# A change to a kernel

A Trainium2 kernel in raw Bass. Each change is traced through the code before it is run; then its result is given, and at the end why.

## The inputs

From the reference program:

~~~python
kernel_name = 'mk_seq_postln_d1_jaxref_r8_7a7bdb'
~~~

The reference program's inputs, by name, type and shape:

~~~text
L0_attn_x: float32 [4, 1024, 128]
L0_attn_time_decay: float32 [128]
L0_attn_time_first: float32 [128]
L0_attn_time_mix_k: float32 [1, 1, 128]
L0_attn_time_mix_v: float32 [1, 1, 128]
L0_attn_time_mix_r: float32 [1, 1, 128]
L0_attn_W_key: float32 [128, 128]
L0_attn_W_value: float32 [128, 128]
L0_attn_W_receptance: float32 [128, 128]
L0_attn_W_output: float32 [128, 128]
L0_ffn_centroids: float32 [8, 128]
L0_ffn_routing_bias: float32 [8]
L0_ffn_Wfc_r: float32 [8, 512, 128]
L0_ffn_Wproj_r: float32 [8, 128, 512]
L0_ffn_Wfc_sh: float32 [2, 512, 128]
L0_ffn_Wproj_sh: float32 [2, 128, 512]
~~~

## The kernel

This version passes the check below. Parts that the changes do not touch are left out, as marked.

~~~python
from contextlib import ExitStack
import numpy as np
import concourse.bass as bass
from concourse import mybir
ALU = mybir.AluOpType
ACT = mybir.ActivationFunctionType
AX_X = mybir.AxisListType.X
F32 = mybir.dt.float32
F16 = mybir.dt.float16
I32 = mybir.dt.int32
U32 = mybir.dt.uint32
P = 128
B, T, C = 4, 1024, 128
TOKENS = B * T
CH = 512
TILES = CH // P
CHUNKS = TOKENS // CH
HALVES = T // CH
NT = TOKENS // P
E = 8
NS = 2
TOP_K = 2
FF = 512
FC = FF // P
SF = NS * FC
UT = 256
UH = UT // P
CAP = TOKENS + UT
ROW = 2 * C + 2
# ... lines 30 to 35 stand in the diff
SX = 64.0
SH = 16.0
K_ID, K_I8, K_EB, K_EN, K_IU, K_END = np.cumsum([0, P, TILES * E, E, E, UNITS]).tolist()
class Chunk:
    def __init__(self, half, par):
        self.half, self.par, self.n = half, par, half * 2 + par
LAST0, LAST1 = (Chunk(CHUNKS // 2 - 1, i) for i in range(2))
def build(nc, xT, w_att, vecs, w_sh, w_rt, cent, bias, kf, kh, kid, out):
    ctx = ExitStack()
    with ctx:
        def sb(name, shape, dt=F32):
            return ctx.enter_context(nc.sbuf_tensor(name, shape, dt))
        def sem(name):
            return ctx.enter_context(nc.semaphore(name))
        sorted_x = nc.dram_tensor("sorted_x", (DUMP + UT, ROW), F16, kind="Internal").ap()
        routed_y = nc.dram_tensor("routed_y", (TOKENS * TOP_K, C), F32, kind="Internal").ap()
        consts = sb("consts", [P, K_END])
        half_consts = sb("half_consts", [P, 3 * P], F16)
        row_ids = sb("row_ids", [P, NT, TOP_K], I32)
        ident = consts[:, K_ID:K_ID + P]
        iota8 = consts[:, K_I8:K_I8 + TILES * E]
        iota_u = consts[:, K_IU:K_IU + UNITS]
        ident_h = half_consts[:, 0:P]
        before = half_consts[:, P:2 * P]
        ones_h = half_consts[:, 2 * P:3 * P]
        vec = sb("vec", [P, 5])
        att_raw = sb("att_raw", [P, 4, C])
        one_minus = sb("one_minus", [P, 3])
        att_w = sb("att_w", [P, 3, 2, C])
# ... lines 65 to 73 left out
        rt_w = sb("rt_w", [P, E, 2, 2 * FF], F16)
# ... lines 75 to 90 left out
        ln_m = sb("ln_m", [P, TILES])
# ... lines 92 to 95 left out
        var_e = sb("var_e", [P, TILES])
        half_bits = sb("half_bits", [P, TILES], I32)
        root = sb("root", [P, TILES])
        rs_a = sb("rs_a", [P, TILES])
        rs_b = sb("rs_b", [P, TILES])
        rstd = sb("rstd", [P, TILES])
        shift = sb("shift", [P, TILES])
        x1 = [sb(f"x1_{i}", [P, TILES, C]) for i in range(2)]
        base = sb("base", [P, NT, C])
# ... lines 105 to 112 left out
        top_f = sb("top_f", [P, TOP_K, TILES])
        hot = sb("hot", [P, TOP_K, TILES * E])
        chosen = sb("chosen", [P, TILES * E], F16)
        hot_s = sb("hot_s", [P, TOP_K, TILES * E])
        got = sb("got", [P, TOP_K, TILES])
# ... lines 118 to 121 left out
        mix = sb("mix", [P, TOP_K, NT])
        slot_e = sb("slot_e", [P, TILES * E])
        taken = sb("taken", [P, E])
        hot_r = sb("hot_r", [P, TOP_K, TILES * E])
        slot_f = sb("slot_f", [P, TOP_K, TILES])
        slot = [sb(f"slot{i}", [P, TOP_K, TILES], I32) for i in range(2)]
        cnt_f = sb("cnt_f", [P, E])
        cnt_i = sb("cnt_i", [P, E], I32)
        tile_i = sb("tile_i", [P, E], I32)
# ... lines 131 to 133 left out
        past = sb("past", [P, UNITS, E])
        past_c = sb("past_c", [P, UNITS, E])
        unit_e = sb("unit_e", [P, UNITS])
        unit_s = sb("unit_s", [P, UNITS])
        unit_j = sb("unit_j", [P, UNITS])
# ... lines 139 to 145 stand in the diff
        ys = [sb(f"ys{i}", [P, UH, C]) for i in range(RING)]
        unit_id = [sb(f"unit_id{i}", [P, UH], I32) for i in range(RING)]
        waiter = sb("waiter", [P, UH], I32)
        no_ids = sb("no_ids", [P, UH], I32)
# ... lines 150 to 156 stand in the diff
        ps = ctx.enter_context(nc.psum_tensor("ps", [P, 8, 512], F32))
        K, V, R, ATT = (ps[:, i, :] for i in range(4))
        HID = [hid[i // 2][:, i % 2 * CH:(i % 2 + 1) * CH] for i in range(4)]
        TR = ps[:, 4, :].bitcast(F16).rearrange("p (s n) -> p s n", s=2)
        FCB = [ps[:, 5 + i, :] for i in range(2)]
# ... lines 162 to 167 left out
        YU = [ps[:, 6 + i, 0:UH * C] for i in range(2)]
        consts_in = sem("consts_in")
        att_in = sem("att_in")
# ... lines 171 to 174 left out
        prep = sem("prep")
# ... lines 176 to 235 left out
        table_ready = sem("table_ready")
# ... lines 237 to 244 left out
        u_y = sem("u_y")
        u_ys = sem("u_ys")
        y_out = [sem(f"y_out{i}") for i in range(RING)]
        gapt_done = sem("gapt_done")
# ... lines 249 to 259 stand in the diff
        block = ctx.enter_context(nc.Block())
        out_v = out.rearrange("b (h t p) d -> (b h) p t d", p=P, t=TILES)
        yl_v = routed_y.rearrange("(c t p k) d -> c p t (k d)", p=P, t=TILES, k=TOP_K)
        @block.sync
        def _(sp):
            def load_chunk(c):
                first = isinstance(c.half, int) and c.half == 0
                if not first:
                    sp.wait_ge(att_ready, c.n - 1)
                src = xT[:, bass.ds(c.half, 1), c.par * CH:c.par * CH + CH + 1]
                sp.dma_start(xt[c.par][:, :], src.rearrange("p a n -> p (a n)")).then_inc(xt_in[c.par], 16)
                if not first:
                    sp.wait_ge(w_low, c.n - 1)
                sp.dma_start(stage[c.par][:, :],
                             w_rt[bass.ds(c.n, 1), :, :].rearrange("a p n -> (a p) n")).then_inc(stage_in[c.par], 16)
            sp.dma_start(att_raw[:, :, :], w_att).then_inc(att_in, 16)
            sp.dma_start(vec[:, :], vecs).then_inc(att_in, 16)
            load_chunk(Chunk(0, 0))
            sp.dma_start(consts[:, :], kf).then_inc(consts_in, 16)
            sp.dma_start(half_consts[:, :], kh).then_inc(consts_in, 16)
            sp.dma_start(row_ids[:, :, :], kid).then_inc(consts_in, 16)
            sp.dma_start(cent_raw[:, :], cent).then_inc(shared_in, 16)
            sp.dma_start(bias_row[:, :], bias).then_inc(shared_in, 16)
            sp.dma_start(sh_raw[:, :, :], w_sh).then_inc(shared_in, 16)
            load_chunk(Chunk(0, 1))
            sp.wait_ge(pad_made, 2)
            sp.dma_start(sorted_x[DUMP:DUMP + UT, :].rearrange("(j p) w -> p j w", p=P), pad[:, :, :]).then_inc(pads_out, 16)
            with sp.Fori(1, CHUNKS // 2) as h:
# ... lines 288 to 295 stand in the diff
                r = sp.value_load(unit_row[0:1, bass.ds(u, 1)], min_val=0, max_val=DUMP)
                if not (isinstance(g, int) and g == 0):
                    sp.wait_ge(u_turned, u - RING + 1)
                    sp.wait_ge(u_ids, u - RING + 1)
                sp.dma_start(xs[j][:, :, :], sorted_x[bass.ds(r, UT), :].rearrange("(j p) w -> p j w", p=P)).then_inc(xs_in[j], 16)
            sp.wait_ge(pads_out, 16 * (E + 1))
            for i in range(2):
                sp.wait_ge(scattered[i], CHUNKS // 2 * TILES * TOP_K * 16)
            sp.wait_ge(table_ready, 1)
            for j in range(RING):
                load_unit(j, 0, j)
            with sp.Fori(1, UNITS // RING) as g:
                for j in range(RING):
# ... lines 309 to 316 stand in the diff
            load_results(Chunk(0, 1))
            with sp.Fori(1, CHUNKS // 2) as h:
                load_results(Chunk(h, 0))
                load_results(Chunk(h, 1))
        @block.tensor
        def _(pe):
            def mix_x(c, i, bank, ready):
                nc.tensor.matmul(bank, att_w[:, i, 0, :], xt[c.par][:, 1:CH + 1], start=True, stop=False)
                nc.tensor.matmul(bank, att_w[:, i, 1, :], xt[c.par][:, 0:CH], start=False, stop=True).then_inc(ready, 1)
            def turn(c):
                pe.wait_ge(rows_done, c.n + 1)
                for s in range(2):
                    for t in range(TILES):
                        mm = nc.tensor.transpose(TR[:, s, t * P:(t + 1) * P], rows[c.par][:, t, s * C:(s + 1) * C], ident_h)
# ... lines 331 to 348 left out
            def shared_fc(c, f):
                n = c.n * SF + f
                if not (isinstance(n, int) and n < 2):
# ... lines 352 to 356 left out
            def shared_proj(c, f):
                if f == 0 and not (isinstance(c.n, int) and c.n == 0):
                    pe.wait_ge(base_done, c.n)
                pe.wait_ge(hid_done, c.n * SF + f + 1)
                for t in range(TILES):
                    mm = nc.tensor.matmul(Y[:, t * C:(t + 1) * C], HID[f % 4][:, t * P:(t + 1) * P], sh_raw[:, 1, f * P:(f + 1) * P],
                                          start=(f == 0 and t == 0), stop=(f == SF - 1), skip_group_check=True)
                mm.then_inc(proj_done, 1)
            def attend_out(c):
                pe.wait_ge(gated_done, c.n + 1)
                for t in range(TILES):
                    o = ATT[:, t * P:(t + 1) * P]
                    nc.tensor.matmul(o, gated[:, t * P:(t + 1) * P], att_raw[:, 3, :], start=(t == 0), stop=False, skip_group_check=True)
# ... lines 370 to 372 left out
            def step(c, q, n):
                if q is not None:
                    route(q)
                for f in range(SF + 1):
                    if q is not None and f < SF:
                        shared_fc(q, f)
                    if f == 1 and n is not None:
                        mix_k(n)
# ... lines 381 to 387 stand in the diff
                if n is not None:
                    mix_x(n, 1, V, v_ready)
                if c is not None:
                    turn(c)
                if n is not None:
                    if q is not None:
                        pe.wait_ge(taken_done, q.n + 1)
                    mix_x(n, 2, R, r_ready)
            def mix_k(c):
                pe.wait_ge(xt_in[c.par], c.half * 16 + 16)
# ... lines 398 to 405 stand in the diff
            step(Chunk(0, 0), None, Chunk(0, 1))
            pe.wait_ge(prep, PREP_ALL)
            pe.wait_ge(shared_in, 48)
            step(Chunk(0, 1), Chunk(0, 0), Chunk(1, 0))
            with pe.Fori(1, CHUNKS // 2 - 1) as h:
                step(Chunk(h, 0), Chunk(h - 1, 1), Chunk(h, 1))
                step(Chunk(h, 1), Chunk(h, 0), Chunk(h + 1, 0))
            step(LAST0, Chunk(CHUNKS // 2 - 2, 1), LAST1)
            step(LAST1, LAST0, None)
            step(None, LAST1, None)
            def unit_turn(u, g, j):
                pe.wait_ge(xs_in[j], g * 16 + 16)
                if not (isinstance(u, int) and u < 2):
                    pe.wait_ge(u_xt, u - 1)
                for s in range(2):
                    for k in range(UH):
# ... lines 422 to 429 stand in the diff
                for f in range(FC):
                    if f % 2 == 0 and not (isinstance(u, int) and u < 2):
                        pe.wait_ge(u_hid, u * 2 - 3 + f // 2)
                    for i, (a, s) in enumerate(((0, 0), (0, 1), (1, 0))):
                        mm = nc.tensor.matmul(FCU[j % 2][:, f * UT:(f + 1) * UT], w[a][:, f * P:(f + 1) * P], x1t[j % 2][:, s, 0:UT],
                                              start=(f % 2 == 0 and i == 0), stop=(i == 2), skip_group_check=True)
                    if f % 2 == 1:
                        mm.then_inc(u_fc, 1)
            def unit_proj(u, j, e):
                w = [rt_w[:, bass.ds(e, 1), s, FF:2 * FF].rearrange("p a n -> p (a n)") for s in range(2)]
                if not (isinstance(u, int) and u < 2):
                    pe.wait_ge(u_ys, u - 1)
                for f in range(FC):
                    if f % 2 == 0:
                        pe.wait_ge(u_hidl, u * 2 + 1 + f // 2)
                    for k in range(UH):
                        h = [x[j % 2][:, f * UT + k * P:f * UT + (k + 1) * P] for x in (hid_h, hid_l)]
                        for i, (s, a) in enumerate(((0, 0), (0, 1), (1, 0))):
                            mm = nc.tensor.matmul(YU[j % 2][:, k * C:(k + 1) * C], h[s], w[a][:, f * P:(f + 1) * P],
                                                  start=(f == 0 and k == 0 and i == 0), stop=(f == FC - 1 and i == 2),
                                                  skip_group_check=True)
                mm.then_inc(u_y, 1)
            pe.wait_ge(base_done, CHUNKS)
            pe.wait_ge(taken_done, CHUNKS)
            pe.wait_ge(w_low, E)
            pe.wait_ge(table_ready, 1)
            first = experts_of(0)
            unit_turn(0, 0, 0)
            for j in range(RING - 1):
                unit_turn(j + 1, 0, j + 1)
                unit_fc(j, j, first[j])
# ... lines 461 to 476 stand in the diff
                act.wait_ge(diff_done, c.n * 2 + 2)
                nc.scalar.activation(relu[:, 0, :, :], diff[:, :, :], ACT.Relu).then_inc(relu_done, 1)
                nc.scalar.activation(relu[:, 1, :, :], diff[:, :, :], ACT.Relu, scale=-1.0).then_inc(relu_done, 1)
            def exps(c):
# ... lines 481 to 486 left out
            def high_weights(c):
                act.wait_ge(stage_in[c.par], c.half * 16 + 16)
                nc.scalar.activation(rt_w[:, bass.ds(c.n, 1), 0, :].rearrange("p a n -> p (a n)"), stage[c.par][:, :],
                                     ACT.Copy, scale=SW).then_inc(w_high, 1)
            def normalise(c):
                act.wait_ge(norm_done, c.n * 2 + 2)
                for t in range(TILES):
                    nc.scalar.activation(x1[c.par][:, t, :], ATT[:, t * P:(t + 1) * P], ACT.Identity,
                                         bias=shift[:, t:t + 1], scale=rstd[:, t:t + 1]).then_inc(x1_done, 1)
# ... lines 496 to 501 left out
            def shared_gelu(c, f):
                n = c.n * SF + f
                act.wait_ge(fc_ready, n + 1)
                if not (isinstance(n, int) and n < 4):
                    act.wait_ge(proj_done, n - 3)
                nc.scalar.activation(HID[f % 4], FCB[f % 2], ACT.Gelu, scale=1.0 / (SW * SX)).then_inc(hid_done, 1)
            def step(c, q, n):
                if q is not None:
# ... lines 510 to 512 left out
                if c is not None:
                    high_weights(c)
                if q is not None:
                    for f in range(2, SF - 1):
                        shared_gelu(q, f)
                if n is not None:
                    relus(n)
                if q is not None:
                    shared_gelu(q, SF - 1)
                if c is not None:
                    normalise(c)
                if n is not None:
                    exps(n)
                if c is not None:
                    copy_turned(c)
                if n is not None:
                    gates(n)
            act.wait_ge(att_in, 32)
            nc.scalar.activation(decay[:, :], vec[:, 0:1], ACT.Exp).then_inc(decay_done, 1)
# ... lines 532 to 536 left out
            with act.Fori(1, CHUNKS // 2 - 1) as h:
                step(Chunk(h, 0), Chunk(h - 1, 1), Chunk(h, 1))
                step(Chunk(h, 1), Chunk(h, 0), Chunk(h + 1, 0))
            step(LAST0, Chunk(CHUNKS // 2 - 2, 1), LAST1)
            step(LAST1, LAST0, None)
            step(None, LAST1, None)
            act.wait_ge(gap_done, CHUNKS)
            nc.scalar.activation(gap_e[:, :], gap[:, :], ACT.Exp, scale=-1.0).then_inc(gapt_done, 1)
            def unit_xt(u, j):
                act.wait_ge(u_turned, u + 1)
                if not (isinstance(u, int) and u < 2):
                    act.wait_ge(u_fc, u * 2 - 2)
                nc.scalar.activation(x1t[j % 2][:, :, 0:UT], TRU[j % 2], ACT.Copy).then_inc(u_xt, 1)
            def unit_gelu(u, j):
                for h in range(2):
                    part = slice(h * 2 * UT, (h + 1) * 2 * UT)
                    act.wait_ge(u_fc, u * 2 + 1 + h)
                    if not (isinstance(u, int) and u < 2):
                        act.wait_ge(u_hidl, u * 2 - 3 + h)
                    nc.scalar.activation(hid[j % 2][:, part], FCU[j % 2][:, part], ACT.Gelu, scale=1.0 / (SW * SX)).then_inc(u_hid, 1)
            def unit_y(u, g, j):
                act.wait_ge(u_y, u + 1)
                if not (isinstance(g, int) and g == 0):
                    act.wait_ge(y_out[j], g * (16 * UH))
                nc.scalar.activation(ys[j][:, :, :], YU[j % 2], ACT.Copy, scale=1.0 / (SW * SH)).then_inc(u_ys, 1)
            act.wait_ge(hid_done, CHUNKS * SF)
            act.wait_ge(proj_done, CHUNKS * SF)
# ... lines 564 to 569 left out
            with act.Fori(1, UNITS // RING) as g:
                for j in range(RING):
                    u = g * RING + j
                    unit_xt(u, j)
                    unit_gelu(u - 1, (j - 1) % RING)
                    unit_y(u - 2, g - 1 if j < 2 else g, (j - 2) % RING)
# ... lines 576 to 581 stand in the diff
                    act.wait_ge(stored[c.par], c.half * 16)
                for t in range(TILES):
                    nc.scalar.activation(fin[c.par][:, t, :], acc2[c.par][:, t, :], ACT.Identity,
# ... lines 585 to 595 stand in the diff
        def _(dve):
            v = nc.vector
            def per_tile(x):
                return x.rearrange("p (t e) -> p t e", e=E)
            def scan_max(c):
                S = state[c.par]
                if c.par == 1:
                    dve.wait_ge(q_done, c.n)
                    v.tensor_copy(S[:, :, 0:1], state[0][:, :, CH:CH + 1]).then_inc(carried, 1)
                    dve.wait_ge(carried, c.half + 1)
                dve.wait_ge(k_ready, c.n + 1)
                v.tensor_tensor_scan(S[:, 0, 1:CH + 1], w_row[:, :], K, S[:, 0, 0:1], ALU.add, ALU.max).then_inc(o_done, 1)
                dve.wait_ge(o_done, c.n + 1)
                v.scalar_tensor_tensor(out=diff[:, 0, :], in0=S[:, 0, 0:CH], scalar=neg_w[:, 0:1], in1=K,
                                       op0=ALU.add, op1=ALU.subtract).then_inc(diff_done, 1)
                v.scalar_tensor_tensor(out=diff[:, 1, :], in0=K, scalar=vec[:, 1:2], in1=S[:, 0, 0:CH],
                                       op0=ALU.add, op1=ALU.subtract).then_inc(diff_done, 1)
# ... lines 613 to 618 left out
            def scan_p(c):
                S = state[c.par]
                dve.wait_ge(b2v_done, c.n + 1)
                v.tensor_tensor_scan(S[:, 1, 1:CH + 1], expd[:, 1, 0, :], b2v[:, :], S[:, 1, 0:1], ALU.mult, ALU.add).then_inc(p_done, 1)
            def scan_q(c):
                S = state[c.par]
                v.tensor_tensor_scan(S[:, 2, 1:CH + 1], expd[:, 1, 0, :], expd[:, 0, 0, :], S[:, 2, 0:1], ALU.mult, ALU.add).then_inc(q_done, 1)
            def denominators(c):
# ... lines 627 to 629 left out
                v.tensor_tensor(den[:, :], aq[:, :], expd[:, 1, 1, :], ALU.add).then_inc(den_done, 1)
            def invert(c):
                dve.wait_ge(gate_done, c.n + 1)
                dve.wait_ge(den_done, c.n + 1)
                v.scalar_tensor_tensor(out=both[:, :], in0=exp_r[:, :], scalar=1.0, in1=den[:, :],
                                       op0=ALU.add, op1=ALU.mult).then_inc(both_done, 1)
                dve.wait_ge(both_done, c.n + 1)
                v.reciprocal(inverse[:, :], both[:, :]).then_inc(inverse_done, 1)
# ... lines 638 to 641 left out
            def stats(c, src, eps, bst_s, mv_s, var_s):
# ... lines 643 to 646 left out
                v.tensor_tensor(ln_s[:, :], bst[:, :, 2], bst[:, :, 5], ALU.add).then_inc(mv_s, 1)
                v.tensor_tensor(ln_m[:, :], bst[:, :, 1], bst[:, :, 4], ALU.add).then_inc(mv_s, 1)
# ... lines 649 to 651 left out
                v.tensor_scalar(ln_e[:, :], ln_s[:, :], 1.0 / C, eps, ALU.mult, ALU.add).then_inc(mv_s, 1)
                dve.wait_ge(mv_s, c.n * 5 + 5)
                v.scalar_tensor_tensor(out=var_e[:, :], in0=ln_q[:, :], scalar=0.25, in1=ln_e[:, :],
                                       op0=ALU.mult, op1=ALU.add).then_inc(var_s, 1)
                dve.wait_ge(var_s, c.n + 1)
            def rsqrt(c, rs_s, norm_s):
                done = [0]
                def link(ins):
                    ins.then_inc(rs_s, 1)
                    done[0] += 1
                    dve.wait_ge(rs_s, c.n * (2 + 3 * NEWTON - 1) + done[0])
                link(v.tensor_scalar(half_bits[:, :], var_e[:, :].bitcast(I32), 1, None, ALU.logical_shift_right))
                link(v.tensor_scalar(root[:, :].bitcast(I32), half_bits[:, :], -1.0, float(0x5f3759df), ALU.mult, ALU.add))
                for i in range(NEWTON):
                    link(v.tensor_tensor(rs_a[:, :], root[:, :], root[:, :], ALU.mult))
                    link(v.scalar_tensor_tensor(out=rs_b[:, :], in0=rs_a[:, :], scalar=-0.5, in1=var_e[:, :],
                                                op0=ALU.mult, op1=ALU.mult))
                    last = v.scalar_tensor_tensor(out=rstd[:, :] if i == NEWTON - 1 else root[:, :], in0=rs_b[:, :], scalar=1.5,
                                                  in1=root[:, :], op0=ALU.add, op1=ALU.mult)
                    if i < NEWTON - 1:
                        link(last)
                last.then_inc(norm_s, 1)
                dve.wait_ge(norm_s, c.n * 2 + 1)
                v.scalar_tensor_tensor(out=shift[:, :], in0=ln_m[:, :], scalar=-0.5, in1=rstd[:, :],
                                       op0=ALU.mult, op1=ALU.mult).then_inc(norm_s, 1)
# ... lines 677 to 679 left out
            def split_rows(c):
                dve.wait_ge(x1_done, c.n * TILES + TILES)
                if not (isinstance(c.half, int) and c.half == 0):
                    dve.wait_ge(scattered[c.par], c.half * (TILES * TOP_K * 16))
                x = x1[c.par][:, :, :]
                v.tensor_scalar(rows[c.par][:, :, 0:C], x, SX, None, ALU.mult).then_inc(high_done, 1)
                dve.wait_ge(high_done, c.n + 1)
                v.scalar_tensor_tensor(out=rows[c.par][:, :, C:2 * C], in0=x, scalar=SX, in1=rows[c.par][:, :, 0:C],
                                       op0=ALU.mult, op1=ALU.subtract).then_inc(rows_done, 1)
            def take_logits(c):
                dve.wait_ge(logit_ready, c.n + 1)
                v.tensor_scalar(logits[:, 0, :], LOGIT, 1.0 / (SW * SX), None, ALU.mult).then_inc(logits_done, 1)
                v.scalar_tensor_tensor(out=logits[:, 1, :], in0=LOGIT, scalar=1.0 / (SW * SX), in1=bias_row[:, :],
                                       op0=ALU.mult, op1=ALU.add).then_inc(logits_done, 1)
            def choose(c):
                dve.wait_ge(expl_done, c.n + 1)
                v.tensor_scalar(exps_1[:, :, :], exps_l[:, :, :], 1.0, None, ALU.add).then_inc(exp1_done, 1)
                dve.wait_ge(exp1_done, c.n + 1)
                v.reciprocal(scores[:, :, :], exps_1[:, :, :]).then_inc(scores_done, 1)
# ... lines 699 to 703 left out
            def choose_index(c):
# ... lines 705 to 707 left out
                v.tensor_copy(top_f[:, :, :].rearrange("p k t -> p t k"), top_i[:, :, 0:TOP_K]).then_inc(topf_done, 1)
                dve.wait_ge(topf_done, c.n + 1)
                for k in range(TOP_K):
                    v.tensor_tensor(per_tile(hot[:, k, :]), per_tile(iota8),
                                    top_f[:, k, :].unsqueeze(2).to_broadcast([P, TILES, E]), ALU.is_equal).then_inc(hot_done, 1)
                dve.wait_ge(hot_done, c.n * 2 + 2)
                v.tensor_tensor(chosen[:, :], hot[:, 0, :], hot[:, 1, :], ALU.add).then_inc(chosen_done, 1)
            def gaps(c):
                v.tensor_tensor(hot_s[:, :, :], hot[:, :, :],
                                scores[:, 0:1, :].to_broadcast([P, TOP_K, TILES * E]), ALU.mult).then_inc(hots_done, 1)
                dve.wait_ge(hots_done, c.n + 1)
                v.tensor_reduce(got[:, :, :], hot_s[:, :, :].rearrange("p k (t e) -> p k t e", e=E), AX_X, ALU.add).then_inc(got_done, 1)
                dve.wait_ge(got_done, c.n + 1)
                v.tensor_tensor(gap[:, bass.ds(c.n * TILES, TILES)], got[:, 0, :], got[:, 1, :], ALU.subtract).then_inc(gap_done, 1)
            def slots(c):
                dve.wait_ge(rank_ready, c.n + 1)
                if not (isinstance(c.n, int) and c.n == 0):
                    dve.wait_ge(taken_done, c.n)
                v.tensor_tensor(per_tile(slot_e[:, :]), per_tile(RANK), taken[:, :].unsqueeze(1).to_broadcast([P, TILES, E]),
                                ALU.add).then_inc(slote_done, 1)
                dve.wait_ge(slote_done, c.n + 1)
                v.tensor_tensor(taken[:, :], TOTAL, taken[:, :], ALU.add).then_inc(taken_done, 1)
                v.tensor_tensor(hot_r[:, :, :], hot[:, :, :],
                                slot_e[:, :].unsqueeze(1).to_broadcast([P, TOP_K, TILES * E]), ALU.mult).then_inc(hotr_done, 1)
                dve.wait_ge(hotr_done, c.n + 1)
                v.tensor_reduce(slot_f[:, :, :], hot_r[:, :, :].rearrange("p k (t e) -> p k t e", e=E), AX_X, ALU.add).then_inc(slotf_done, 1)
                dve.wait_ge(slotf_done, c.n + 1)
                v.tensor_copy(slot[c.par][:, :, :], slot_f[:, :, :]).then_inc(slot_done, 1)
            def low_weights(c):
                high, low = (rt_w[:, bass.ds(c.n, 1), s, :].rearrange("p a n -> p (a n)") for s in range(2))
# ... lines 738 to 740 left out
            def add_shared(c):
                dve.wait_ge(proj_done, c.n * SF + SF)
                v.scalar_tensor_tensor(out=base[:, bass.ds(c.n * TILES, TILES), :], in0=Y.rearrange("p (t d) -> p t d", d=C),
                                       scalar=0.5, in1=x1[c.par][:, :, :],
                                       op0=ALU.mult, op1=ALU.add).then_inc(base_done, 1)
            def step(c, q, n):
                if c is not None:
                    values(c)
                if q is not None:
                    take_logits(q)
                if c is not None:
                    scan_p(c)
                if q is not None:
                    choose(q)
                if c is not None:
                    scan_q(c)
                if q is not None:
                    choose_max(q)
                if c is not None:
                    denominators(c)
                if q is not None:
                    choose_index(q)
                if c is not None:
                    invert(c)
                    gated_out(c)
                if n is not None:
                    scan_max(n)
                if q is not None:
                    slots(q)
                if c is not None:
                    norm_stats(c)
                    rsqrt(c, rs_step, norm_done)
                if q is not None:
                    gaps(q)
                if c is not None:
                    low_weights(c)
                    split_rows(c)
                if q is not None and c is None:
                    units_table()
                if q is not None:
                    add_shared(q)
            def units_table():
                tab = [0]
                def link(ins):
                    ins.then_inc(table, 1)
                    tab[0] += 1
                    dve.wait_ge(table, tab[0])
                dve.wait_ge(taken_done, CHUNKS)
                v.tensor_copy(end_row[:, :], taken[:, :]).then_inc(ends_ready, 1)
                link(v.tensor_tensor(cnt_f[:, :], taken[:, :], consts[:, K_EN:K_EN + E], ALU.add))
                link(v.tensor_copy(cnt_i[:, :], cnt_f[:, :]))
                link(v.tensor_scalar(tile_i[:, :], cnt_i[:, :], UT.bit_length() - 1, None, ALU.logical_shift_right))
                link(v.tensor_copy(tile_f[:, :], tile_i[:, :]))
                link(v.tensor_tensor_scan(cum[:, :], ones8[:, :], tile_f[:, :], 0.0, ALU.mult, ALU.add))
                cum_b = cum[:, :].unsqueeze(1).to_broadcast([P, UNITS, E])
                link(v.tensor_tensor(past[:, :, :], iota_u.unsqueeze(2).to_broadcast([P, UNITS, E]), cum_b, ALU.is_ge))
                link(v.tensor_reduce(unit_e[:, :], past[:, :, :], AX_X, ALU.add))
                link(v.tensor_tensor(past_c[:, :, :], past[:, :, :], cum_b, ALU.mult))
                link(v.tensor_reduce(unit_s[:, :], past_c[:, :, :], AX_X, ALU.max))
                link(v.tensor_tensor(unit_j[:, :], iota_u, unit_s[:, :], ALU.subtract))
                link(v.tensor_scalar(unit_r[:, :], unit_e[:, :], float(CAP), None, ALU.mult))
# ... lines 802 to 822 stand in the diff
            counted(v.tensor_scalar(w_row[:, :], w_row[:, :], neg_w[:, 0:1], None, ALU.add))
            dve.wait_ge(prep, count[0])
            scan_max(Chunk(0, 0))
            step(Chunk(0, 0), None, Chunk(0, 1))
            dve.wait_ge(consts_in, 48)
            dve.wait_ge(shared_in, 48)
            counted(v.tensor_copy(taken[:, :], consts[:, K_EB:K_EB + E]))
            counted(v.tensor_scalar(cent_w[:, 0, :], cent_raw[:, :], SW, None, ALU.mult))
            counted(v.tensor_scalar(sh_w[:, 0, :], sh_raw[:, 0, :], SW, None, ALU.mult))
            dve.wait_ge(prep, count[0])
            counted(v.scalar_tensor_tensor(out=cent_w[:, 1, :], in0=cent_raw[:, :], scalar=SW, in1=cent_w[:, 0, :],
                                           op0=ALU.mult, op1=ALU.subtract))
            counted(v.scalar_tensor_tensor(out=sh_w[:, 1, :], in0=sh_raw[:, 0, :], scalar=SW, in1=sh_w[:, 0, :],
                                           op0=ALU.mult, op1=ALU.subtract))
            assert count[0] == PREP_ALL, count[0]
            step(Chunk(0, 1), Chunk(0, 0), Chunk(1, 0))
            with dve.Fori(1, CHUNKS // 2 - 1) as h:
                step(Chunk(h, 0), Chunk(h - 1, 1), Chunk(h, 1))
                step(Chunk(h, 1), Chunk(h, 0), Chunk(h + 1, 0))
            step(LAST0, Chunk(CHUNKS // 2 - 2, 1), LAST1)
            step(LAST1, LAST0, None)
            step(None, LAST1, None)
            dve.wait_ge(gapt_done, 1)
            v.tensor_scalar(gap_1[:, :], gap_e[:, :], 1.0, None, ALU.add).then_inc(mix_step, 1)
            dve.wait_ge(mix_step, 1)
            v.reciprocal(gap_r[:, :], gap_1[:, :]).then_inc(mix_step, 1)
            dve.wait_ge(mix_step, 2)
            v.tensor_scalar(mix[:, 0, :], gap_r[:, :], 0.5, None, ALU.mult).then_inc(mix_done, 1)
            v.tensor_scalar(mix[:, 1, :], gap_r[:, :], -0.5, 0.5, ALU.mult, ALU.add).then_inc(mix_done, 1)
            def unit_split(u, j):
                for h in range(2):
                    part = slice(h * 2 * UT, (h + 1) * 2 * UT)
                    dve.wait_ge(u_hid, u * 2 + 1 + h)
                    if h == 0 and not (isinstance(u, int) and u < 2):
# ... lines 857 to 861 left out
            for j in range(RING):
                unit_split(j, j)
            with dve.Fori(1, UNITS // RING) as g:
                for j in range(RING):
# ... lines 866 to 892 stand in the diff
            def numerator_a(c):
                pool.wait_ge(p_done, c.n + 1)
                pool.wait_ge(exp_out, c.n + 1)
                g_.tensor_tensor(ap_[:, :], expd[:, 0, 1, :], state[c.par][:, 1, 0:CH], ALU.mult).then_inc(ap_done, 1)
            def numerator_b(c):
                pool.wait_ge(ap_done, c.n + 1)
                pool.wait_ge(bv_done, c.n + 1)
                g_.tensor_tensor(num[:, :], ap_[:, :], bv[:, :], ALU.add).then_inc(num_done, 1)
            def result_rows(c, k):
                if k == 0:
                    pool.wait_ge(rows_done, c.n + 1)
                    pool.wait_ge(slot_done, c.n + 1)
                    if not (isinstance(c.half, int) and c.half == 0):
                        pool.wait_ge(scattered[c.par], c.half * (TILES * TOP_K * 16))
                else:
                    pool.wait_ge(scattered[c.par], c.half * (TILES * TOP_K * 16) + TILES * 16)
                g_.tensor_copy(rows[c.par][:, :, 2 * C:ROW].bitcast(I32),
                               row_ids[:, bass.ds(c.n * TILES, TILES), k:k + 1]).then_inc(ids_done, 1)
                pool.wait_ge(ids_done, c.n * 2 + k + 1)
            def scatter(c, k):
                for t in range(TILES):
                    g_.indirect_dma_start(sorted_x, bass.IndirectOffsetOnAxis(ap=slot[c.par][:, k, t:t + 1].bitcast(U32), axis=0),
                                          rows[c.par][:, t, :], None).then_inc(scattered[c.par], 16)
            def step(c, q):
                if c is not None:
                    numerator_a(c)
                    numerator_b(c)
                if q is not None:
                    for k in range(TOP_K):
                        result_rows(q, k)
                        g_.tensor_tensor(waiter[:, :], no_ids[:, :], no_ids[:, :], ALU.add)
                        scatter(q, k)
            pool.wait_ge(consts_in, 48)
            g_.memset(no_ids[:, :], 0).then_inc(ids_made, 1)
            pool.wait_ge(ids_made, 1)
            g_.memset(pad[:, :, 0:2 * C], 0.0).then_inc(pad_made, 1)
            g_.memset(pad[:, :, 2 * C:ROW].bitcast(I32), TOKENS * TOP_K).then_inc(pad_made, 1)
            step(Chunk(0, 0), None)
            step(Chunk(0, 1), Chunk(0, 0))
            with pool.Fori(1, CHUNKS // 2) as h:
                step(Chunk(h, 0), Chunk(h - 1, 1))
                step(Chunk(h, 1), Chunk(h, 0))
            step(None, Chunk(CHUNKS // 2 - 1, 1))
            def unit_ids(u, g, j):
                pool.wait_ge(xs_in[j], g * 16 + 16)
                if not (isinstance(g, int) and g == 0):
                    pool.wait_ge(y_out[j], g * (16 * UH))
                g_.tensor_tensor(unit_id[j][:, :], xs[j][:, :, 2 * C:ROW].bitcast(I32).rearrange("p k a -> p (k a)"),
                                 no_ids[:, :], ALU.add).then_inc(u_ids, 1)
            def put_results(j):
                for k in range(UH):
                    g_.indirect_dma_start(routed_y, bass.IndirectOffsetOnAxis(ap=unit_id[j][:, k:k + 1].bitcast(U32), axis=0),
                                          ys[j][:, k, :], None, bounds_check=TOKENS * TOP_K - 1,
# ... lines 946 to 952 left out
            with pool.Fori(1, UNITS // RING) as g:
                for j in range(RING):
                    u = g * RING + j
                    pool.wait_ge(u_ids, u)
                    pool.wait_ge(u_ys, u)
                    unit_ids(u, g, j)
                    put_results((j - 1) % RING)
# ... lines 960 to 966 stand in the diff
    from concourse import mybir as _mybir
    from concourse.bass_utils import run_bass_kernel_spmd as _run
    a = {k: _np.asarray(x) for k, x in inputs.items()}
    x = a["L0_attn_x"]
    xT = _np.zeros((C, B, T + 1), _np.float32)
    xT[:, :, 1:] = x.transpose(2, 0, 1)
    w_att = _np.stack([a[f"L0_attn_W_{n}"].T for n in ("key", "value", "receptance", "output")], axis=1)
    vecs = _np.stack([a[f"L0_attn_time_{n}"].reshape(C) for n in ("decay", "first", "mix_k", "mix_v", "mix_r")], axis=1)
    def layers(fc, proj):
        n = fc.shape[0]
        one = fc.transpose(0, 2, 1)
        two = proj.reshape(n, C, FC, P).transpose(0, 3, 2, 1).reshape(n, P, FF)
# ... lines 979 to 988 left out
    kf[:, K_IU:K_IU + UNITS] = _np.arange(UNITS)
    kh = _np.concatenate([_np.eye(P), _np.triu(_np.ones((P, P)), 1), _np.ones((P, P))], axis=1).astype(_np.float16)
    token = _np.arange(NT)[None, :, None] * P + _np.arange(P)[:, None, None]
    kid = (token * TOP_K + _np.arange(TOP_K)[None, None, :]).astype(_np.int32)
# ... lines 993 to 998 left out
    args.append(nc.dram_tensor("out_0", (B, T, C), _mybir.dt.float32, kind="ExternalOutput").ap())
# ... lines 1000 to 1002 left out
~~~

## The check

Each version is built for the chip and then run in the instruction-level simulator with its race detector on. The run must end, and the outputs must be finite and agree with the reference within bounds. A version can fail by a data race, a semaphore race, a deadlock, NaN or inf, wrong values, a read of memory that it has not written, or a refusal by the build. The simulator fills memory that was never written with NaN and refuses most reads of bytes that still belong to an earlier tile.

## Change 1, to the kernel above

~~~diff
--- before.py
+++ after.py
@@ -30,6 +30,7 @@
 DUMP = E * CAP
 UNITS = 4 * -(-((TOP_K * TOKENS + E * (UT - 1)) // UT) // 4)
 RING = 4
+EXPERT_BITS = E.bit_length() - 1
 EPS = 1e-5
 NEWTON = 3
 SW = 64.0
@@ -139,7 +140,10 @@
         unit_r = sb("unit_r", [P, UNITS])
         unit_r2 = sb("unit_r2", [P, UNITS])
         unit_row = sb("unit_row", [P, UNITS], I32)
-        unit_w = sb("unit_w", [P, UNITS], I32)
+        unit_w = sb("unit_w", [P, UNITS + RING])
+        unit_w2 = sb("unit_w2", [P, UNITS + 2])
+        unit_w4 = sb("unit_w4", [P, UNITS])
+        unit_w5 = sb("unit_w5", [P, UNITS], I32)
         end_row = sb("end_row", [P, E], I32)
         pad = sb("pad", [P, UH, ROW], F16)
         xs = [sb(f"xs{i}", [P, UH, ROW], F16) for i in range(RING)]
@@ -150,7 +154,7 @@
         hid = [sb(f"hid{i}", [P, FC * UT]) for i in range(2)]
         hid_h = [sb(f"hid_h{i}", [P, FC * UT], F16) for i in range(2)]
         hid_l = [sb(f"hid_l{i}", [P, FC * UT], F16) for i in range(2)]
-        yl = [sb(f"yl{i}", [P, TILES, TOP_K * C]) for i in range(2)]
+        yl = rt_w.rearrange("p e s n -> p (e s n)").bitcast(F32).rearrange("p (n d) -> p n d", d=TOP_K * C)
         acc = [sb(f"acc{i}", [P, TILES, C]) for i in range(2)]
         acc2 = [sb(f"acc2{i}", [P, TILES, C]) for i in range(2)]
         fin = [sb(f"fin{i}", [P, TILES, C]) for i in range(2)]
@@ -249,11 +253,12 @@
         mix_step = sem("mix_step")
         mix_done = sem("mix_done")
         yl_in = [sem(f"yl_in{i}") for i in range(2)]
-        acc_step = sem("acc_step")
+        acc_done = sem("acc_done")
+        acc2_done = sem("acc2_done")
+        f_root = sem("f_root")
         f_bst = sem("f_bst")
         f_mv = sem("f_mv")
         f_var = sem("f_var")
-        f_rs = sem("f_rs")
         f_norm = sem("f_norm")
         fin_done = sem("fin_done")
         stored = [sem(f"stored{i}") for i in range(2)]
@@ -288,8 +293,8 @@
                 load_chunk(Chunk(h, 0))
                 load_chunk(Chunk(h, 1))
             sp.wait_ge(ends_ready, 1)
-            with sp.Fori(0, E) as e:
-                r = sp.value_load(end_row[0:1, bass.ds(e, 1)], min_val=0, max_val=DUMP)
+            ends = nc.values_load_multi_w_load_instructions(end_row[0:1, 0:E], engines=[mybir.EngineType.SP], min_val=0, max_val=DUMP)[1]
+            for r in ends:
                 sp.dma_start(sorted_x[bass.ds(r, UT), :].rearrange("(j p) w -> p j w", p=P),
                              pad[:, :, :]).then_inc(pads_out, 16)
             def load_unit(u, g, j):
@@ -309,8 +314,9 @@
                     load_unit(g * RING + j, g, j)
             def load_results(c):
                 if not (isinstance(c.half, int) and c.half == 0):
-                    sp.wait_ge(acc_step, (c.n - 1) * (2 * TILES))
-                sp.dma_start(yl[c.par][:, :, :], yl_v[bass.ds(c.n, 1)].rearrange("a p t n -> (a p) t n")).then_inc(yl_in[c.par], 16)
+                    sp.wait_ge(yl_in[c.par], c.half * 16)
+                sp.dma_start(yl[:, bass.ds(c.n * TILES, TILES), :],
+                             yl_v[bass.ds(c.n, 1)].rearrange("a p t n -> (a p) t n")).then_inc(yl_in[c.par], 16)
             for j in range(RING):
                 sp.wait_ge(y_out[j], UNITS // RING * 16 * UH)
             load_results(Chunk(0, 0))
@@ -381,7 +387,7 @@
                     if q is not None:
                         if f > 0:
                             shared_proj(q, f - 1)
-                        if f == 4:
+                        if f == (4 if c is not None else 1):
                             rank(q)
                     if f == 5 and c is not None:
                         attend_out(c)
@@ -398,8 +404,9 @@
                 if not (isinstance(c.n, int) and c.n == 0):
                     pe.wait_ge(diff_done, c.n * 2)
                 mix_x(c, 0, K, k_ready)
-            pe.wait_ge(prep, 8)
+            pe.wait_ge(prep, PREP_K)
             mix_k(Chunk(0, 0))
+            pe.wait_ge(prep, PREP_MIX)
             mix_x(Chunk(0, 0), 2, R, r_ready)
             mix_x(Chunk(0, 0), 1, V, v_ready)
             pe.wait_ge(consts_in, 48)
@@ -422,8 +429,8 @@
                         mm = nc.tensor.transpose(TRU[j % 2][:, s, k * P:(k + 1) * P], xs[j][:, k, s * C:(s + 1) * C], ident_h)
                 mm.then_inc(u_turned, 1)
             def experts_of(u):
-                return nc.values_load_multi_w_load_instructions(
-                    unit_w[0:1, bass.ds(u, 2 * RING)], engines=[mybir.EngineType.PE], min_val=0, max_val=E - 1)[1]
+                packed = pe.value_load(unit_w5[0:1, bass.ds(u, 1)], min_val=0, max_val=E ** (RING + 1) - 1)
+                return [(packed >> (EXPERT_BITS * i)) & (E - 1) for i in range(RING + 1)]
             def unit_fc(u, j, e):
                 w = [rt_w[:, bass.ds(e, 1), s, 0:FF].rearrange("p a n -> p (a n)") for s in range(2)]
                 pe.wait_ge(u_xt, u + 1)
@@ -461,16 +468,16 @@
                 if j > 0:
                     unit_proj(j - 1, j - 1, first[j - 1])
             with pe.Fori(1, UNITS // RING) as g:
-                e = experts_of((g - 1) * RING)
+                e = experts_of(g * RING - 2)
                 for j in range(RING):
                     u = g * RING + j
                     unit_turn(u, g, j)
-                    unit_fc(u - 1, (j - 1) % RING, e[RING + j - 1])
-                    unit_proj(u - 2, (j - 2) % RING, e[RING + j - 2])
-            last = experts_of(UNITS - 2 * RING)
-            unit_fc(UNITS - 1, RING - 1, last[2 * RING - 1])
-            unit_proj(UNITS - 2, RING - 2, last[2 * RING - 2])
-            unit_proj(UNITS - 1, RING - 1, last[2 * RING - 1])
+                    unit_fc(u - 1, (j - 1) % RING, e[j + 1])
+                    unit_proj(u - 2, (j - 2) % RING, e[j])
+            last = experts_of(UNITS - 2)
+            unit_fc(UNITS - 1, RING - 1, last[1])
+            unit_proj(UNITS - 2, RING - 2, last[0])
+            unit_proj(UNITS - 1, RING - 1, last[1])
         @block.scalar
         def _(act):
             def relus(c):
@@ -576,6 +583,9 @@
             unit_gelu(UNITS - 1, RING - 1)
             unit_y(UNITS - 2, UNITS // RING - 1, RING - 2)
             unit_y(UNITS - 1, UNITS // RING - 1, RING - 1)
+            def roots(c):
+                act.wait_ge(f_var, c.n + 1)
+                nc.scalar.activation(root[:, :], var_e[:, :], ACT.Sqrt).then_inc(f_root, 1)
             def finish(c):
                 act.wait_ge(f_norm, c.n * 2 + 2)
                 if not (isinstance(c.half, int) and c.half == 0):
@@ -585,11 +595,15 @@
                                          bias=shift[:, t:t + 1], scale=rstd[:, t:t + 1]).then_inc(fin_done, 1)
                 act.wait_ge(fin_done, c.n * TILES + TILES)
                 act.dma_start(out_v[bass.ds(c.n, 1)].rearrange("a p t n -> (a p) t n"), fin[c.par][:, :, :]).then_inc(stored[c.par], 16)
+            roots(Chunk(0, 0))
             finish(Chunk(0, 0))
-            finish(Chunk(0, 1))
+            roots(Chunk(0, 1))
             with act.Fori(1, CHUNKS // 2) as h:
+                finish(Chunk(h - 1, 1))
+                roots(Chunk(h, 0))
                 finish(Chunk(h, 0))
-                finish(Chunk(h, 1))
+                roots(Chunk(h, 1))
+            finish(LAST1)
             for i in range(2):
                 act.wait_ge(stored[i], CHUNKS // 2 * 16)
         @block.vector
@@ -802,21 +816,31 @@
                 link(v.scalar_tensor_tensor(out=unit_r2[:, :], in0=unit_j[:, :], scalar=float(UT), in1=unit_r[:, :],
                                             op0=ALU.mult, op1=ALU.add))
                 link(v.tensor_scalar(unit_row[:, :], unit_r2[:, :], float(DUMP), None, ALU.min))
-                v.tensor_scalar(unit_w[:, :], unit_e[:, :], float(E - 1), None, ALU.min).then_inc(table_ready, 1)
+                link(v.memset(unit_w[:, UNITS:UNITS + RING], 0.0))
+                link(v.tensor_scalar(unit_w[:, 0:UNITS], unit_e[:, :], float(E - 1), None, ALU.min))
+                link(v.scalar_tensor_tensor(out=unit_w2[:, :], in0=unit_w[:, 1:UNITS + 3], scalar=float(E), in1=unit_w[:, 0:UNITS + 2],
+                                            op0=ALU.mult, op1=ALU.add))
+                link(v.scalar_tensor_tensor(out=unit_w4[:, :], in0=unit_w2[:, 2:UNITS + 2], scalar=float(E ** 2),
+                                            in1=unit_w2[:, 0:UNITS], op0=ALU.mult, op1=ALU.add))
+                v.scalar_tensor_tensor(out=unit_w5[:, :], in0=unit_w[:, RING:UNITS + RING], scalar=float(E ** RING), in1=unit_w4[:, :],
+                                       op0=ALU.mult, op1=ALU.add).then_inc(table_ready, 1)
             count = [0]
             def counted(ins):
                 ins.then_inc(prep, 1)
                 count[0] += 1
-            dve.wait_ge(att_in, 32)
-            counted(v.tensor_scalar(one_minus[:, :], vec[:, 2:5], -1.0, 1.0, ALU.mult, ALU.add))
-            dve.wait_ge(prep, 1)
-            for i in range(3):
-                counted(v.tensor_scalar(att_w[:, i, 0, :], att_raw[:, i, :], vec[:, 2 + i:3 + i], None, ALU.mult))
-                counted(v.tensor_scalar(att_w[:, i, 1, :], att_raw[:, i, :], one_minus[:, i:i + 1], None, ALU.mult))
             counted(v.memset(w_row[:, :], 0.0))
             counted(v.memset(state[0][:, 0, 0:1], -1e38))
             counted(v.memset(state[0][:, 1:3, 0:1], 0.0))
             counted(v.memset(ones8[:, :], 1.0))
+            dve.wait_ge(att_in, 32)
+            counted(v.tensor_scalar(one_minus[:, :], vec[:, 2:5], -1.0, 1.0, ALU.mult, ALU.add))
+            dve.wait_ge(prep, count[0])
+            for i in range(3):
+                counted(v.tensor_scalar(att_w[:, i, 0, :], att_raw[:, i, :], vec[:, 2 + i:3 + i], None, ALU.mult))
+                counted(v.tensor_scalar(att_w[:, i, 1, :], att_raw[:, i, :], one_minus[:, i:i + 1], None, ALU.mult))
+                if i == 0:
+                    assert count[0] == PREP_K
+            assert count[0] == PREP_MIX
             dve.wait_ge(decay_done, 1)
             counted(v.tensor_scalar(neg_w[:, :], decay[:, :], -1.0, None, ALU.mult))
             dve.wait_ge(prep, count[0])
@@ -866,27 +890,40 @@
                     unit_split(g * RING + j, j)
             def combine(c):
                 dve.wait_ge(yl_in[c.par], c.half * 16 + 16)
+                if not (isinstance(c.half, int) and c.half == 0):
+                    dve.wait_ge(fin_done, (c.n - 1) * TILES)
                 for t in range(TILES):
                     n = c.n * TILES + t
-                    v.scalar_tensor_tensor(out=acc[c.par][:, t, :], in0=yl[c.par][:, t, 0:C], scalar=mix[:, 0, bass.ds(n, 1)],
-                                           in1=base[:, bass.ds(n, 1), :].rearrange("p a d -> p (a d)"),
-                                           op0=ALU.mult, op1=ALU.add).then_inc(acc_step, 1)
-                for t in range(TILES):
-                    n = c.n * TILES + t
-                    dve.wait_ge(acc_step, c.n * (2 * TILES) + t + 1)
-                    v.scalar_tensor_tensor(out=acc2[c.par][:, t, :], in0=yl[c.par][:, t, C:2 * C], scalar=mix[:, 1, bass.ds(n, 1)],
-                                           in1=acc[c.par][:, t, :], op0=ALU.mult, op1=ALU.add).then_inc(acc_step, 1)
-                dve.wait_ge(acc_step, (c.n + 1) * (2 * TILES))
-                if not (isinstance(c.n, int) and c.n == 0):
-                    dve.wait_ge(fin_done, c.n * TILES)
+                    dve.wait_ge(acc_done, n + 1)
+                    v.scalar_tensor_tensor(out=acc2[c.par][:, t, :], in0=yl[:, bass.ds(n, 1), C:2 * C].rearrange("p a d -> p (a d)"),
+                                           scalar=mix[:, 1, bass.ds(n, 1)],
+                                           in1=acc[c.par][:, t, :], op0=ALU.mult, op1=ALU.add).then_inc(acc2_done, 1)
+            def last_stats(c):
+                dve.wait_ge(acc2_done, (c.n + 1) * TILES)
                 stats(c, [acc2[c.par][:, t, :] for t in range(TILES)], EPS / 4, f_bst, f_mv, f_var)
-                rsqrt(c, f_rs, f_norm)
+            def last_norm(c):
+                dve.wait_ge(f_root, c.n + 1)
+                v.reciprocal(rstd[:, :], root[:, :]).then_inc(f_norm, 1)
+                dve.wait_ge(f_norm, c.n * 2 + 1)
+                v.scalar_tensor_tensor(out=shift[:, :], in0=ln_m[:, :], scalar=-0.5, in1=rstd[:, :],
+                                       op0=ALU.mult, op1=ALU.mult).then_inc(f_norm, 1)
             dve.wait_ge(mix_done, 2)
             combine(Chunk(0, 0))
+            last_stats(Chunk(0, 0))
             combine(Chunk(0, 1))
+            last_norm(Chunk(0, 0))
+            last_stats(Chunk(0, 1))
             with dve.Fori(1, CHUNKS // 2) as h:
                 combine(Chunk(h, 0))
+                dve.wait_ge(fin_done, (h * 2 - 1) * TILES)
+                last_norm(Chunk(h - 1, 1))
+                last_stats(Chunk(h, 0))
                 combine(Chunk(h, 1))
+                dve.wait_ge(fin_done, h * 2 * TILES)
+                last_norm(Chunk(h, 0))
+                last_stats(Chunk(h, 1))
+            dve.wait_ge(fin_done, (CHUNKS - 1) * TILES)
+            last_norm(LAST1)
         @block.gpsimd
         def _(pool):
             g_ = nc.gpsimd
@@ -960,7 +997,24 @@
             pool.wait_ge(u_ids, UNITS)
             pool.wait_ge(u_ys, UNITS)
             put_results(RING - 1)
-PREP_ALL = 18
+            def first_results(c):
+                pool.wait_ge(yl_in[c.par], c.half * 16 + 16)
+                if not (isinstance(c.half, int) and c.half == 0):
+                    pool.wait_ge(acc2_done, (c.n - 1) * TILES)
+                g_.tensor_tensor(waiter[:, :], no_ids[:, :], no_ids[:, :], ALU.add)
+                for t in range(TILES):
+                    n = c.n * TILES + t
+                    g_.scalar_tensor_tensor(out=acc[c.par][:, t, :], in0=yl[:, bass.ds(n, 1), 0:C].rearrange("p a d -> p (a d)"),
+                                            scalar=mix[:, 0, bass.ds(n, 1)],
+                                            in1=base[:, bass.ds(n, 1), :].rearrange("p a d -> p (a d)"),
+                                            op0=ALU.mult, op1=ALU.add).then_inc(acc_done, 1)
+            pool.wait_ge(mix_done, 2)
+            first_results(Chunk(0, 0))
+            first_results(Chunk(0, 1))
+            with pool.Fori(1, CHUNKS // 2) as h:
+                first_results(Chunk(h, 0))
+                first_results(Chunk(h, 1))
+PREP_K, PREP_MIX, PREP_ALL = 7, 11, 18
 def kernel(**inputs):
     import numpy as _np
     import concourse.bacc as _bacc
~~~

### Trace

1. Hunks in order.
- `EXPERT_BITS` = 3.
- `unit_w` becomes F32 [P, 44]; `unit_w2` [P, 42], `unit_w4` [P, 40] and I32 `unit_w5` [P, 40] are new.
- `yl` becomes an F32 view of `rt_w` instead of two buffers.
- `acc_step` is replaced by `acc_done` and `acc2_done`; `f_rs` by `f_root`.
- SP: the pad loop becomes eight loaded values. `load_results` waits on `yl_in` and writes its own part of `yl`.
- PE: `rank(q)` moves to f = 1 when c is None. `prep` waits become `PREP_K` and `PREP_MIX`. Experts come from one packed word.
- ACT: `roots` is added and `finish` is skewed by one chunk.
- DVE: packing chain, reordered prep, `combine` halved, `last_stats` and `last_norm`.
- Pool: `first_results` makes `acc`.

2. Packing. UNITS: (8192 + 2040)//256 = 39, rounded up to 40. `unit_w2` takes in0 `unit_w[:, 1:43]` and in1 `[:, 0:42]`, 42 each. `unit_w4` takes `unit_w2[:, 2:42]` and `[:, 0:40]`, 40 each. `unit_w5` takes `unit_w[:, 4:44]`, whose last four columns the new memset writes. Each producer is a `link`, which waits on `table` before its consumer. The largest word is 8**5 - 1 = 32767, exact in fp32 and within `max_val`. `unit_w5` itself carries `table_ready`, on which PE waits.

3. Are the indices right? `experts_of(g * RING - 2)` at g = 1 holds units 2 to 6. At j = 0, u = 4: fc of unit 3 uses `e[1]`, proj of unit 2 uses `e[0]`. At j = 3, u = 7: fc of 6 uses `e[4]`, proj of 5 uses `e[3]`. At g = 9 the word starts at 34, and the last use is fc of 38 with `e[4]`. The tail reads word 38: unit 38 is `last[0]`, unit 39 `last[1]`. The prologue uses `first[0..2]`. All match. Shift and mask on a loaded value is an expression the builder must lower; nothing printed shows it refused.

4. Prep. Four memsets, `one_minus` 5, `att_w[:, 0]` 6 and 7: `PREP_K` = 7 fits `mix_k`, which uses i = 0. Four more make 11 before i = 2 and i = 1. Then `neg_w` 12, `w_row` 13, `taken`, `cent_w`, `sh_w` 14 to 16, the two low parts 17 and 18. `PREP_ALL` holds. `one_minus` is waited for with `count[0]` = 5 and the read of `vec` still follows `att_in`. The memsets precede `scan_max` by the wait at 13.

5. Pads. `end_row[0:1, 0:E]` gives eight registers, as many as PE's former load of 2 * RING. The destinations start at ends at most e*CAP + TOKENS and extend UT = CAP - TOKENS rows, so they are disjoint. `pads_out` still reaches 16 * (E + 1).

6. Early `rank`. Could PE wait for `chosen` while ACT waits for PE? In the last step PE issues `route`, fc 0, fc 1, proj 0, then `rank`. ACT's printed later gelus begin at f = 2, so whatever the three omitted lines hold of gelus 0 and 1, their fc inputs are already issued. `rank`'s own body is left out. Could it overwrite TOTAL while the previous `slots` reads it? `shared_proj(q, 0)` comes before and waits `base_done` >= 7; DVE runs `add_shared` for chunk 6 after its `slots`, so that read is over.

7. `yl` over `rt_w`. Size: 8 * 2 * 1024 F16 is 32 KiB per partition, or 32 rows of 256 F32, with NT = 32. Are PE's weight reads finished when the DMA lands? SP waits every `y_out[j]` at its full 10 * 16 * UH; those scatters follow `u_ys`, which follows `u_y` on the last matmul of each unit. PE matmuls complete in program order, so all fc and proj reads are done, and the weight writes lie before them. Each chunk then has its own four rows, so no reuse remains. Two loads of one parity are kept apart by `sp.wait_ge(yl_in[c.par], c.half * 16)`, as the Trainium skill's DMA page asks for one semaphore shared by transfers.

8. Pool. `first_results` reads `yl` after `yl_in`, and `mix` after `mix_done` >= 2. `base` was written by DVE: PE waited `base_done` for all chunks before the units, and Pool's `u_ys` waits lie after that. Its `acc[par]` was read by `combine` two chunks back: chunk 2 waits `acc2_done` >= 4, chunk 7 >= 24, which is combines 0 to 5. No PSUM operand is involved, and each Q7 core stays on its partitions. The Trainium skill does not say that a scalar-pointer form is barred on GpSimd.

9. `combine`. It waits `acc_done` >= n + 1 per tile, in Pool's order. `acc2[par]` was read by `finish` two chunks back: chunk 2 waits `fin_done` >= 4, chunk 3 >= 8, chunk 7 >= 24. Sufficient.

10. Removed waits: `fin_done` >= c.n * TILES guarded `rstd` and `shift`. It reappears before `last_norm`: chunk 1 needs finish 0, and at h = 1 waits (2 - 1) * 4 = 4; chunk 2 waits 8; chunk 7 waits 28 after the loop. Chunk 0 follows `normalise`, closed by `x1_done` in `split_rows`.

11. `var_e`, `root`, `ln_m`. `last_stats` of chunk 1 rewrites `var_e` and `ln_m` after `last_norm(Chunk(0, 0))`, which waited `f_root` >= 1, so ACT has read `var_e`. In the loop, norm of 1 precedes stats of 2, norm of 2 precedes stats of 3. `ln_m` is consumed by the preceding `shift` op, and `stats` rewrites it only behind its wait on `f_bst`, which the `bn_stats` issued after that op raise. ACT rewrites `root` at `f_var` >= n + 1, after DVE waited for the reciprocal through `f_norm` >= 2n - 1. Closed in both directions.

12. Does the skew cycle? DVE: combine 0, stats 0, combine 1, norm 0, stats 1. ACT: root 0, finish 0 at `f_norm` 2, root 1 at `f_var` 2. At h = 1 DVE's combine 2 needs `fin_done` 4, already given; norm 1 needs `f_root` 2; stats 2 gives `f_var` 3. ACT finish 1 at `f_norm` 4, root 2. Combine 3 needs `fin_done` 8 from finish 1. Each wait has an earlier supplier. `finish(Chunk(h - 1, 1))` at h = 1 waits `stored[1]` >= 0, harmless; the final chunk 7 waits 48.

13. Values. 1/sqrt(`var_e`) equals the former Newton result; the ScalarE page measures sqrt at 58 ULP, far within a layer norm's need. `acc` then `acc2` repeats the old sum.

14. Weighing: no fault is established. The riskiest access is the `yl` DMA over the expert weights, closed by `sp.wait_ge(y_out[j], UNITS // RING * 16 * UH)`. What remains is builder risk in the unsliced `rt_w.rearrange`, the shifted expert values and Pool's new instruction. A pass is expected.

Verdict before the run: it passes the check (chance of passing: 82 in 100).

### Result

The version was refused by the build.

~~~text
ValueError: I-4847: Engine Pool is invalid for TensorScalarPtr instruction. Must be DVE. A scalar_tensor_tensor runs only on the Vector engine (DVE), and the compiler refuses the program. Use nc.vector.scalar_tensor_tensor
  line 1054, in kernel: build(nc, *args)
  line 927, in build: @block.gpsimd
  line 1012, in _: first_results(Chunk(0, 0))
  line 1007, in first_results: g_.scalar_tensor_tensor(out=acc[c.par][:, t, :], in0=yl[:, bass.ds(n, 1), 0:C].rearrange("p a d -> p (a d)"),
~~~

## Trying a fix

The build refuses `g_.scalar_tensor_tensor` at line 1007 of the message, reached from `first_results(Chunk(0, 0))` at line 1012 inside the gpsimd block: this form runs only on DVE. Change 1 set it off by moving the first half of `combine` to Pool with its Vector instruction unchanged. Step 8 of the trace checked only ordering and PSUM. The same helper serves all three printed calls, and no other printed Pool line uses the form. The repair has to compute `yl * mix + base` on Pool with an instruction the kernel already issues there, `tensor_tensor`: first a product with `mix` broadcast, then the sum with `base`. Moving the work back to DVE would undo the change. The sum reads what the product wrote, so a completion wait must separate them, and the counts of `acc_done` must follow.

~~~diff
--- before.py
+++ after.py
@@ -893,7 +893,7 @@
                 if not (isinstance(c.half, int) and c.half == 0):
                     dve.wait_ge(fin_done, (c.n - 1) * TILES)
+                dve.wait_ge(acc_done, c.n * 2 + 2)
                 for t in range(TILES):
                     n = c.n * TILES + t
-                    dve.wait_ge(acc_done, n + 1)
                     v.scalar_tensor_tensor(out=acc2[c.par][:, t, :], in0=yl[:, bass.ds(n, 1), C:2 * C].rearrange("p a d -> p (a d)"),
                                            scalar=mix[:, 1, bass.ds(n, 1)],
@@ -1003,10 +1003,11 @@
                     pool.wait_ge(acc2_done, (c.n - 1) * TILES)
                 g_.tensor_tensor(waiter[:, :], no_ids[:, :], no_ids[:, :], ALU.add)
-                for t in range(TILES):
-                    n = c.n * TILES + t
-                    g_.scalar_tensor_tensor(out=acc[c.par][:, t, :], in0=yl[:, bass.ds(n, 1), 0:C].rearrange("p a d -> p (a d)"),
-                                            scalar=mix[:, 0, bass.ds(n, 1)],
-                                            in1=base[:, bass.ds(n, 1), :].rearrange("p a d -> p (a d)"),
-                                            op0=ALU.mult, op1=ALU.add).then_inc(acc_done, 1)
+                g_.tensor_tensor(acc[c.par][:, :, :], yl[:, bass.ds(c.n * TILES, TILES), 0:C],
+                                 mix[:, 0, bass.ds(c.n * TILES, TILES)].unsqueeze(2).to_broadcast([P, TILES, C]),
+                                 ALU.mult).then_inc(acc_done, 1)
+                pool.wait_ge(acc_done, c.n * 2 + 1)
+                g_.tensor_tensor(acc[c.par][:, :, :], acc[c.par][:, :, :],
+                                 base[:, bass.ds(c.n * TILES, TILES), :], ALU.add).then_inc(acc_done, 1)
+                pool.wait_ge(acc_done, c.n * 2 + 2)
             pool.wait_ge(mix_done, 2)
             first_results(Chunk(0, 0))
~~~

Both new instructions are `tensor_tensor`, which Pool already issues. Each chunk adds two to `acc_done`: the sum waits for 2n + 1, and `combine` and the next chunk wait for 2n + 2, so product, sum and reader are ordered. The guard on `acc2_done` still covers reuse of `acc`. New risks are the broadcast of a dynamically sliced `mix` and faults the refusal hid in the `yl` overlay, early `rank` or packed experts. The other engines' blocks were traced before this point, which favours a pass. Chance of passing: 80 in 100.

The patched version passed the check.

The run confirms that `tensor_tensor` with the broadcast `mix` builds on Pool and that the new counts hold in the simulator; the patched version was not run on a chip. The patch cures the fault. It gives up the hand-over by tile: `combine` now waits for a whole chunk. Two readings need mending: `first_results` has four printed calls, not "three printed calls", and step 8, said to have "checked only ordering and PSUM", also took up the Q7 partitions and the scalar-pointer form.

## Why change 1 failed

The rule comes from the message: a `scalar_tensor_tensor` belongs to DVE alone. The pair of engine and instruction decides; shapes, semaphores and operands play no part. Before change 1 this arithmetic stood in `combine` as `v.scalar_tensor_tensor` in the vector block, and that protected it.

On a chip. The build refuses this version, so no program exists and nothing reaches a chip.

The trace in hindsight. Step 8 went wrong. It took not having found a bar on a scalar-pointer form as support for the instruction. The code gave grounds to doubt: before the change every printed `scalar_tensor_tensor` is issued through `v`, while Pool's printed compute is `tensor_tensor`, `tensor_copy` and `memset`. The Trainium skill's page "GPSIMD Engine Reference" likewise names those three as work for this engine. None of that is support for the new pairing. Step 14 did list "Pool's new instruction" as builder risk, yet gave it little weight.

Step 7 words the DMA page loosely: that page asks for one semaphore per in-flight slot, not one per stream. The safety there comes from `sp.wait_ge(yl_in[c.par], c.half * 16)`, which lets one load of a parity finish before the next is issued. The deciding waits on `yl_in` and `acc2_done` in step 8 hold and are kept by the patched version.

To carry over. When a change moves an instruction to another engine, check that this engine accepts that very instruction before tracing its semaphores. Here `scalar_tensor_tensor` is refused on Pool, while a `tensor_tensor` multiply and a `tensor_tensor` add build there.
